# A change to a kernel

A Trainium2 kernel in Tile for eight cores. Each change is traced through the code before it is run; then its result is given, and at the end why.

## The inputs

From the reference program:

~~~python
kernel_name = 'mk_adj_ffn_d1_adj_r2_58df77'
~~~

The reference program's inputs, by name, type and shape, before any split over the cores:

~~~text
x: bfloat16 [3327, 256]
adj: bfloat16 [3327, 3327]
L0_gnn_W: bfloat16 [4, 64, 64]
L0_gnn_V: bfloat16 [4, 2, 64, 1]
L0_gnn_enc_bn_gamma: bfloat16 [256]
L0_gnn_enc_bn_beta: bfloat16 [256]
L0_gnn_enc_mlp_W: bfloat16 [256, 256]
L0_gnn_enc_mlp_b: bfloat16 [256]
L0_gnn_enc_mlp_bn_gamma: bfloat16 [256]
L0_gnn_enc_mlp_bn_beta: bfloat16 [256]
L0_gnn_dec_mlp_W: bfloat16 [256, 256]
L0_gnn_dec_mlp_b: bfloat16 [256]
L0_gnn_dec_mlp_bn_gamma: bfloat16 [256]
L0_gnn_dec_mlp_bn_beta: bfloat16 [256]
L0_ffn_Wg: bfloat16 [256, 8]
L0_ffn_bg: bfloat16 [8]
L0_ffn_W1: bfloat16 [8, 256, 1024]
L0_ffn_b1: bfloat16 [8, 1024]
L0_ffn_W2: bfloat16 [8, 1024, 256]
L0_ffn_b2: bfloat16 [8, 256]
~~~

## The kernel

This version passes the check below.

~~~python
import concourse.bass as bass
import concourse.tile as tile
from concourse import mybir
dt = mybir.dt
ALU = mybir.AluOpType
AF = mybir.ActivationFunctionType
BF, F32 = dt.bfloat16, dt.float32
N, F, H = 3327, 256, 4
NT = 26
L = 416
E = 8
FF = 1024
GROUPS = [list(range(8))]
ITS = [(0, 128), (128, 128), (256, 128), (384, 32)]
def input_shard_spec():
    return {}
def kernel(tc, ins, outs):
    nc = tc.nc
    V, S, G, T = nc.vector, nc.scalar, nc.gpsimd, nc.tensor
    out = outs[0]
    pid = nc.partition_id()
    i0 = pid * 384
    c0 = nc.s_assert_within(3072 + 32 * pid - (pid // 4), 3072, 3295,
                            skip_runtime_bounds_check_because="pid is in range(8)")
    x, adj = ins["x"], ins["adj"]
    from contextlib import ExitStack
    es = ExitStack()
    with es:
        es.enter_context(nc.allow_low_precision(reason="bf16 intermediates"))
        cst = es.enter_context(tc.sbuf_pool(name="cst", bufs=1))
        sm = es.enter_context(tc.sbuf_pool(name="sm", bufs=1))
        big = es.enter_context(tc.sbuf_pool(name="big", bufs=1))
        W1 = big.tile([128, E, 2, FF], BF, name="W1")
        Pg = tc.tile_pool(name="Pp", bufs=1, side="right")
        Pp = Pg.__enter__()
        P = Pp.tile([128, NT, H, L], BF, name="P")
        W2a = big.tile([128, 4, 8, F], BF, name="W2a")
        XA = [big.tile([128, NT, 128], BF, name=f"XA{c}") for c in range(2)]
        p0 = tc.sbuf_pool(name="p0", bufs=1)
        p0p = p0.__enter__()
        p00 = tc.sbuf_pool(name="p00", bufs=1)
        p00p = p00.__enter__()
        xl = cst.tile([128, 4, F], BF, name="xl")
        nc.sync.dma_start(out=xl[:, 0:3, :], in_=x[bass.ds(i0, 384), :].rearrange("(k p) f -> p k f", p=128))
        nc.sync.dma_start(out=xl[0:32, 3, :], in_=x[bass.ds(c0, 32), :])
        def load_adj(a, b):
            nc.sync.dma_start_transpose(out=P[:, a:b, 0, 0:384], in_=adj[bass.ds(i0, 384), a * 128:b * 128])
            nc.sync.dma_start_transpose(out=P[:, a:b, 0, 384:416], in_=adj[bass.ds(c0, 32), a * 128:b * 128])
        Wn = p0p.tile([128, 2, 64], BF, name="Wn")
        nc.scalar.dma_start(out=Wn[:], in_=ins["L0_gnn_W"].rearrange("(c r) d e -> (r d) c e", r=2))
        Vr = p00p.tile([128, 2, 2, 64], BF, name="Vr")
        Vv = ins["L0_gnn_V"].rearrange("(c r) w e o -> r c w (e o)", r=2)
        for r in range(2):
            nc.scalar.dma_start(out=Vr[64 * r:64 * r + 64], in_=Vv[r].unsqueeze(0).to_broadcast([64, 2, 2, 64]))
        names = ["enc_bn_gamma", "enc_bn_beta", "enc_mlp_b", "enc_mlp_bn_gamma", "enc_mlp_bn_beta",
                 "dec_mlp_b", "dec_mlp_bn_gamma", "dec_mlp_bn_beta"]
        rows = p0p.tile([128, 128], BF, name="rows")
        We = p0p.tile([128, 2, F], BF, name="We")
        Wd = p0p.tile([128, 2, F], BF, name="Wd")
        Wg = cst.tile([128, 2, E], BF, name="Wg")
        bgb = cst.tile([128, E], BF, name="bgb")
        b2 = cst.tile([E, F], BF, name="b2")
        ident = cst.tile([128, 128], BF, name="ident")
        inv256 = p0p.tile([128, 128], BF, name="inv256")
        Wf = p00p.tile([128, 2, 8], F32, name="Wf")
        Wbd = p0p.tile([128, 2, 128], BF, name="Wbd")
        zero = p0p.tile([128, 128], BF, name="zero")
        i256 = cst.tile([128, 1], BF, name="i256")
        mhalf = cst.tile([128, 32], F32, name="mhalf")
        ones1 = cst.tile([128, 1], BF, name="ones1")
        flags = cst.tile([128, 8], F32, name="flags")
        cnt = cst.tile([128, 1], F32, name="cnt")
        stl = sm.tile([128, 4, 6], F32, name="stl")
        mvl = sm.tile([128, 4, 2], F32, name="mvl")
        warm = sm.tile([128, 4], F32, name="warm")
        warmb = cst.tile([128, L], BF, name="warmb")
        V.memset(warmb[:], 0.0)
        def rsqrt(dst, src_var, eps):
            V.tensor_scalar(dst, src_var, eps, None, ALU.add)
            G.tensor_tensor(dst, dst, mhalf[:, 0:dst.shape[1]], op=ALU.pow)
        with tc.psum_pool(name="acc", bufs=1) as accp:
            acc = [accp.tile([128, 512], F32, name=f"acc{c}") for c in range(2)]
            sums = accp.tile([128, 4, H], F32, name="sums")
            ps = tc.psum_pool(name="ps", bufs=2)
            psp = ps.__enter__()
            order = tc.manual_schedule(engines={nc.tensor.engine, nc.vector.engine, nc.scalar.engine})
            order.__enter__()
            G.memset(ident[:], 0.0)
            G.affine_select(out=ident[:], in_=ident[:], compare_op=ALU.not_equal, fill=1.0,
                            base=0, pattern=[[-1, 128]], channel_multiplier=1)
            G.memset(Wbd[:], 0.0)
            V.memset(Wf[:], 0.0)
            V.memset(inv256[:], 1.0 / 256)
            V.memset(mvl[:], 1.0)
            V.memset(zero[:], 0.0)
            G.memset(i256[:], 1.0 / 256)
            G.memset(mhalf[:], -0.5)
            G.memset(ones1[:], 1.0)
            V.memset(flags[:], 1.0)
            V.memset(flags[:, 4:5], 0.0)
            V.memset(rows[:], 0.0)
            V.memset(warm[:], 0.0)
            for c in range(2):
                for r in range(2):
                    q = slice(64 * r, 64 * r + 64)
                    G.tensor_copy(Wbd[q, c, r * 64:r * 64 + 64], Wn[q, c, :])
            prod = p00p.tile([128, 2, 2, 64], F32, name="prod")
            wvf = p00p.tile([128, 2, 2], F32, name="wvf")
            for w in range(2):
                V.tensor_tensor(prod[:, :, w, :], Wn[:], Vr[:, :, w, :], op=ALU.mult)
            V.reduce_sum(wvf[:], prod[:], axis=mybir.AxisListType.X)
            for r in range(2):
                for c in range(2):
                    q = slice(64 * r, 64 * r + 64)
                    V.tensor_copy(Wf[q, c, 2 * c + r:8:4], wvf[q, c, :])
            Wfb = p00p.tile([128, 2, 8], BF, name="Wfb")
            V.tensor_copy(Wfb[:], Wf[:])
            xlT = cst.tile([128, 2, L], BF, name="xlT")
            tpl = [psp.tile([128, 512], BF, name=f"tpl{c}", tag="a") for c in range(2)]
            for c in range(2):
                for k, (l0, n) in enumerate(ITS):
                    T.transpose(tpl[c][:, l0:l0 + n], xl[:n, k, c * 128:(c + 1) * 128], ident[:n, :n])
                S.copy(xlT[:, c, :], tpl[c][:, 0:L])
            mwf = psp.tile([128, 8], F32, name="mwf", tag="b")
            for c in range(2):
                T.matmul(mwf[:], lhsT=inv256[:], rhs=Wfb[:, c, :], start=(c == 0), stop=(c == 1))
            for k, (l0, n) in enumerate(ITS):
                V.bn_stats(stl[:n, k, :], xl[:n, k, :])
            for k, (l0, n) in enumerate(ITS):
                V.bn_aggr(mvl[:n, k, :], stl[:n, k, :])
            rsl = sm.tile([128, 4], F32, name="rsl")
            tml = sm.tile([128, 4], F32, name="tml")
            V.tensor_scalar(tml[:], mvl[:, :, 1], 1e-5, None, ALU.add)
            S.sqrt(tml[:], tml[:])
            S.activation(warm[:], warm[:], AF.Tanh)
            Wfc = p00p.tile([128, 2, 2, 8], BF, name="Wfc")
            V.tensor_tensor(Wf[:], Wf[:], mwf[:].unsqueeze(1).to_broadcast([128, 2, 8]), op=ALU.subtract)
            V.tensor_copy(Wfc[:, 0], Wf[:])
            V.tensor_tensor(Wfc[:, 1], Wf[:], Wfc[:, 0], op=ALU.subtract)
            V.reciprocal(rsl[:], tml[:])
            fps = psp.tile([128, 4, 8], F32, name="fps", tag="b")
            for k, (l0, n) in enumerate(ITS):
                for i in range(4):
                    T.matmul(fps[:n, k, :], lhsT=xlT[:, i // 2, l0:l0 + n], rhs=Wfc[:, i % 2, i // 2, :],
                             start=(i == 0), stop=(i == 3))
            mw = psp.tile([128, F], F32, name="mw", tag="b")
            for c in range(2):
                T.matmul(mw[:, c * 128:c * 128 + 128], lhsT=inv256[:], rhs=Wbd[:, c, :], start=True, stop=True)
            fl = sm.tile([128, 2, 4, H], F32, name="fl")
            f1h = sm.tile([128, 4, H], BF, name="f1h")
            kn = ((slice(0, 3), 128), (slice(3, 4), 32))
            for kk, n in kn:
                V.tensor_tensor(fl[:n, 1, kk, :], fps[:n, kk, 4:8],
                                rsl[:n, kk].unsqueeze(2).to_broadcast([n, kk.stop - kk.start, H]), op=ALU.mult)
            F2 = sm.tile([128, NT, H], F32, name="F2")
            F2c = sm.tile([32, 8, H], F32, name="F2c")
            with tc.collective(replica_groups=GROUPS, shared_outs=[F2[:, 0:24, :], F2c[:]], sems=1) as cc:
                (r1,) = cc.sems
                i1 = cc.remote_dma_broadcast_einops(F2[:, 0:24, :], fl[:, 1, 0:3, :], remote_sem=r1, repeat="R p k f -> S p (R k) f")
                i1 += cc.remote_dma_broadcast_einops(F2c[:], fl[0:32, 1, 3, :], remote_sem=r1, repeat="R p f -> S p R f")
                cc.wait_inc(r1, i1, acquire=[F2[:, 0:24, :], F2c[:]])
            for kk, n in kn:
                V.tensor_tensor(f1h[:n, kk, :], fps[:n, kk, 0:4],
                                rsl[:n, kk].unsqueeze(2).to_broadcast([n, kk.stop - kk.start, H]), op=ALU.mult)
            F1b = p0p.tile([128, H, L], BF, name="F1b")
            for h in range(H):
                f1p = psp.tile([128, L], F32, name="f1p", tag="a")
                for k, (l0, n) in enumerate(ITS):
                    T.matmul(f1p[:, l0:l0 + n], lhsT=f1h[:n, k, h:h + 1].to_broadcast([n, 128]), rhs=ident[:n, :n],
                             start=True, stop=True)
                (S.copy if h % 2 else V.tensor_copy)(F1b[:, h, :], f1p[:])
            load_adj(0, 4)
            load_adj(4, 10)
            load_adj(10, 25)
            nc.sync.dma_start_transpose(out=P[:, 25:26, 0, 0:384], in_=adj[bass.ds(i0, 384), 3199:3327])
            nc.sync.dma_start_transpose(out=P[:, 25:26, 0, 384:416], in_=adj[bass.ds(c0, 32), 3199:3327])
            mws = p0p.tile([128, F], F32, name="mws")
            Wcf = p0p.tile([128, 2, F], F32, name="Wcf")
            Wcen = p0p.tile([128, 2, 2, F], BF, name="Wcen")
            S.copy(mws[:], mw[:])
            for c in range(2):
                o = slice(128 - c * 128, 256 - c * 128)
                q = slice(c * 128, c * 128 + 128)
                S.mul(Wcf[:, c, o], mws[:, o], -1.0)
                G.tensor_tensor(Wcf[:, c, q], Wbd[:, c, :], mws[:, q], op=ALU.subtract)
            XwL = p0p.tile([128, 2, 4, 128], BF, name="XwL")
            def emit_xw(k):
                l0, n = ITS[k]
                xw = psp.tile([128, F], F32, name="xw", tag="b")
                for i in range(4):
                    T.matmul(xw[:n, :], lhsT=xlT[:, i // 2, l0:l0 + n], rhs=Wcen[:, i % 2, i // 2, :],
                             start=(i == 0), stop=(i == 3))
                V.tensor_scalar(XwL[:n, :, k, :], xw[:n, :].rearrange("p (c f) -> p c f", c=2), rsl[:n, k:k + 1], None, ALU.mult)
            p00.__exit__(None, None, None)
            up = tc.sbuf_pool(name="up", bufs=3)
            upp = up.__enter__()
            Us = {}
            def emit_u(t):
                U = Us[t] = upp.tile([128, H, L], BF, name="U")
                for h in range(H):
                    V.tensor_scalar(U[:, h, :], F1b[:, h, :], F2[:, t, h:h + 1], None, ALU.add)
                S.activation(U[:], U[:], AF.Tanh, scale=0.5)
            def emit_exp(t):
                S.activation(Us[t][:], Us[t][:], AF.Exp, scale=0.5)
            def emit_mask(t):
                U = Us.pop(t)
                if t == 25:
                    G.memset(P[0:1, 25, 0, :], 0.0)
                V.tensor_tensor(P[:, t, 1:4], U[:, 1:4], P[:, t, 0:1, :].to_broadcast([128, 3, L]), op=ALU.mult)
                V.tensor_tensor(P[:, t, 0], U[:, 0], P[:, t, 0, :], op=ALU.mult)
            def emit_pe(t):
                for h in range(H):
                    c, r = h // 2, (h % 2) * 64
                    T.matmul(acc[c][r:r + 64, 0:L], lhsT=XA[c][:, t, r:r + 64], rhs=P[:, t, h, :],
                             start=(t == 0), stop=(t == NT - 1))
                for k, (l0, n) in enumerate(ITS):
                    for h in range(H):
                        T.matmul(sums[:n, k, h:h + 1], lhsT=P[:, t, h, l0:l0 + n], rhs=ones1[:],
                                 start=False, stop=(t == NT - 1), skip_group_check=True)
            for c in range(2):
                S.copy(Wcen[:, 0, c], Wcf[:, c, :])
            emit_u(0)
            for c in range(2):
                V.tensor_tensor(Wcen[:, 1, c], Wcf[:, c, :], Wcen[:, 0, c], op=ALU.subtract)
            emit_xw(0)
            emit_xw(1)
            emit_u(1)
            emit_exp(0)
            emit_xw(2)
            emit_xw(3)
            emit_u(2)
            emit_exp(1)
            XwC = [p0p.tile([32, 8, 128], BF, name=f"XwC{c}") for c in range(2)]
            with tc.collective(replica_groups=GROUPS, shared_outs=[XA[c][:, 0:24, :] for c in range(2)] +
                               [XwC[c][:] for c in range(2)], sems=1) as cc:
                (r2,) = cc.sems
                i2 = 0
                for c in range(2):
                    i2 += cc.remote_dma_broadcast_einops(XA[c][:, 0:24, :], XwL[:, c, 0:3, :], remote_sem=r2, repeat="R p k f -> S p (R k) f")
                    i2 += cc.remote_dma_broadcast_einops(XwC[c][:], XwL[0:32, c, 3, :], remote_sem=r2, repeat="R p f -> S p R f")
                cc.wait_inc(r2, i2, acquire=[XA[c][:, 0:24, :] for c in range(2)] + [XwC[c][:] for c in range(2)])
            for R in range(8):
                q = 32 * (R % 4)
                G.tensor_copy(F2[q:q + 32, 24 + R // 4, :], F2c[:, R, :])
                for c in range(2):
                    G.tensor_copy(XA[c][q:q + 32, 24 + R // 4, :], XwC[c][:, R, :])
            for i, n in enumerate(names):
                nc.sync.dma_start(out=rows[2 * i:2 * i + 2, :], in_=ins["L0_gnn_" + n][:].rearrange("(a b) -> a b", b=128))
            nc.sync.dma_start(out=rows[64:128, :], in_=ins["L0_ffn_b1"][:, :].rearrange("e (a b) -> (e a) b", b=128))
            nc.sync.dma_start(out=We[:], in_=ins["L0_gnn_enc_mlp_W"][:, :].rearrange("(a p) f -> p a f", p=128))
            nc.sync.dma_start(out=Wd[:], in_=ins["L0_gnn_dec_mlp_W"][:, :].rearrange("(a p) f -> p a f", p=128))
            nc.sync.dma_start(out=Wg[:], in_=ins["L0_ffn_Wg"][:, :].rearrange("(a p) f -> p a f", p=128))
            nc.sync.dma_start(out=bgb[:], in_=ins["L0_ffn_bg"][:].unsqueeze(0).to_broadcast([128, E]))
            nc.sync.dma_start(out=b2[:], in_=ins["L0_ffn_b2"][:, :])
            prm = cst.tile([128, 128], F32, name="prm")
            nb = cst.tile([128, 4], F32, name="nb")
            WbdT = cst.tile([128, 2, 128], BF, name="WbdT")
            WeT = cst.tile([128, 2, F], BF, name="WeT")
            WdT = cst.tile([128, 2, F], BF, name="WdT")
            Wgb = sm.tile([128, 2, E], F32, name="Wgb")
            Wgc = cst.tile([128, 2, 2, E], BF, name="Wgc")
            zs = sm.tile([128, 2], F32, name="zs")
            benc = sm.tile([128, 2], F32, name="benc")
            cen = sm.tile([128, 2], F32, name="cen")
            by0 = sm.tile([128, 2], F32, name="by0")
            eps5 = cst.tile([128, 1], F32, name="eps5")
            eps6 = cst.tile([128, 1], F32, name="eps6")
            G.memset(eps5[:], 1e-5)
            G.memset(eps6[:], 1e-6)
            def par(n, c):
                i = 2 * names.index(n) + c
                return prm[:, i:i + 1]
            def par2(n):
                i = 2 * names.index(n)
                return prm[:, i:i + 2]
            def prep0():
                V.tensor_copy(cnt[:], flags[:, bass.ds(pid, 1)])
                tp2 = psp.tile([128, 128], BF, name="tp2", tag="a")
                T.transpose(tp2[:], rows[:], ident[:])
                V.tensor_copy(prm[:], tp2[:])
                V.tensor_scalar(nb[:, 2:4], par2("dec_mlp_b"), -1.0, None, ALU.mult)
            def prep1():
                tp = psp.tile([128, 256], BF, name="tp", tag="a")
                for c in range(2):
                    T.transpose(tp[:, c * 128:(c + 1) * 128], Wbd[:, c, :], ident[:])
                V.tensor_copy(WbdT[:].rearrange("p a b -> p (a b)"), tp[:, 0:256])
            def prep2(src, dst):
                tp3 = psp.tile([128, 2, F], BF, name="tp3", tag="a")
                for a in range(2):
                    for c in range(2):
                        T.transpose(tp3[:, c, a * 128:(a + 1) * 128], src[:, a, c * 128:(c + 1) * 128], ident[:])
                V.tensor_copy(dst[:], tp3[:])
            def prep3():
                be1b = sm.tile([128, 2], BF, name="be1b")
                V.tensor_copy(be1b[:], par2("enc_bn_beta"))
                zb = psp.tile([128, 2], F32, name="zb", tag="a")
                for m in range(2):
                    for c in range(2):
                        T.matmul(zb[:, m:m + 1], lhsT=WeT[:, c, m * 128:(m + 1) * 128], rhs=be1b[:, c:c + 1],
                                 start=(c == 0), stop=(c == 1))
                V.tensor_tensor(benc[:], zb[:], par2("enc_mlp_b"), op=ALU.add)
                V.tensor_scalar(nb[:, 0:2], benc[:], -1.0, None, ALU.mult)
                V.tensor_scalar(cen[:], nb[:, 0:2], 0.0, None, ALU.max)
                V.tensor_scalar(zs[:], benc[:], 0.0, None, ALU.min)
                S.activation(zs[:], zs[:], AF.Exp)
            def prep4():
                V.tensor_tensor(cen[:], cen[:], zs[:], op=ALU.add)
                be2b = sm.tile([128, 2], BF, name="be2b")
                V.tensor_copy(be2b[:], par2("enc_mlp_bn_beta"))
                by = psp.tile([128, 2], F32, name="by", tag="a")
                for c in range(2):
                    T.matmul(by[:, c:c + 1], lhsT=WbdT[:, c, :], rhs=be2b[:, c:c + 1], start=True, stop=True)
                V.tensor_copy(by0[:], by[:])
            def prep5():
                mg = psp.tile([128, E], F32, name="mg", tag="a")
                for c in range(2):
                    T.matmul(mg[:], lhsT=inv256[:], rhs=Wg[:, c, :], start=(c == 0), stop=(c == 1))
                V.tensor_tensor(Wgb[:], Wg[:], mg[:].unsqueeze(1).to_broadcast([128, 2, E]), op=ALU.subtract)
                V.tensor_copy(Wgc[:, 0], Wgb[:])
                V.tensor_tensor(Wgc[:, 1], Wgb[:], Wgc[:, 0], op=ALU.subtract)
            preps = {12: prep0, 13: prep1, 14: lambda: prep2(We, WeT), 15: lambda: prep2(Wd, WdT), 16: prep3, 18: prep4, 19: prep5}
            T.matmul(sums[:].rearrange("p a b -> p (a b)"), lhsT=zero[:], rhs=zero[:, 0:16], start=True, stop=False,
                     skip_group_check=True)
            for t in range(NT):
                if 8 <= t < 24:
                    e = (t - 8) // 2
                    if t % 2 == 0:
                        G.tensor_copy(W1[0:1, e, 0, 0:1], P[0:1, t - 1, 0, 0:1])
                        nc.sync.dma_start(out=W1[:, e], in_=ins["L0_ffn_W1"][e].rearrange("(c p) f -> p c f", p=128))
                    elif e < 4:
                        G.tensor_copy(W2a[0:1, e, 0, 0:1], P[0:1, t - 1, 0, 0:1])
                        nc.sync.dma_start(out=W2a[:, e], in_=ins["L0_ffn_W2"][e].rearrange("(m p) f -> p m f", p=128))
                emit_mask(t)
                if t + 3 < NT:
                    emit_u(t + 3)
                if t + 2 < NT:
                    emit_exp(t + 2)
                if t in preps:
                    preps[t]()
                emit_pe(t)
            order.__exit__(None, None, None)
            up.__exit__(None, None, None)
            rec = sm.tile([128, 4, H], F32, name="rec")
            V.memset(rec[:], 1.0)
            V.tensor_scalar(rec[:, 0:3, :], sums[:, 0:3, :], 1e-30, None, ALU.max)
            V.tensor_scalar(rec[0:32, 3, :], sums[0:32, 3, :], 1e-30, None, ALU.max)
            V.reciprocal(rec[:], rec[:])
            rech = sm.tile([128, 2, 4, H], BF, name="rech")
            V.tensor_copy(rech[:, 0], rec[:])
            V.tensor_tensor(rech[:, 1], rec[:], rech[:, 0], op=ALU.subtract)
            Rb = cst.tile([128, 2, L], F32, name="Rb")
            XaT = cst.tile([128, 2, L], F32, name="XaT", tag="hf", bufs=1)
            for c in range(2):
                rbp = psp.tile([128, L], F32, name="rbp", tag="b")
                for k, (l0, n) in enumerate(ITS):
                    for r in range(2):
                        for w in range(2):
                            T.matmul(rbp[64 * r:64 * r + 64, l0:l0 + n],
                                     lhsT=rech[:n, w, k, 2 * c + r:2 * c + r + 1].to_broadcast([n, 64]),
                                     rhs=ident[:n, :n], start=(w == 0), stop=(w == 1))
                S.copy(Rb[:, c, :], rbp[:])
                V.tensor_tensor(XaT[:, c, :], acc[c][:, 0:L], Rb[:, c, :], op=ALU.mult)
            ps.__exit__(None, None, None)
        p0.__exit__(None, None, None)
        late = es.enter_context(tc.sbuf_pool(name="late", bufs=1))
        ps2 = es.enter_context(tc.psum_pool(name="ps2", bufs=1))
        order = tc.manual_schedule(engines={nc.tensor.engine, nc.vector.engine, nc.scalar.engine})
        order.__enter__()
        def keep_warm(n, tag):
            junk = ps2.tile([128, 512], F32, name="junk", tag=tag)
            for _ in range(n):
                T.matmul(junk[:, 0:L], lhsT=ident[:], rhs=warmb[:], start=True, stop=True)
        def load_table(func):
            S.activation(warm[:], warm[:], func)
        def bn_local(st, src, c):
            V.bn_stats(st[:, c, 0:6], src[:, 0:384])
            V.bn_stats(st[:, c, 6:12], src[:, 385:416])
            V.tensor_copy(st[:, c, 13:14], src[:, 384:385])
        def bn_tile(tagn):
            st = sm.tile([128, 2, 15], F32, name="st" + tagn)
            V.memset(st[:, :, 12:15], 0.0)
            for c in range(2):
                V.tensor_copy(st[:, c, 12:13], cnt[:])
            return st
        def bn_exchange(st, tagn):
            al = sm.tile([128, 2, 8, 15], F32, name="al" + tagn)
            with tc.collective(replica_groups=GROUPS, shared_outs=[al[:]], sems=1) as cc:
                (recv,) = cc.sems
                inc = cc.remote_dma_broadcast_einops(al[:], st[:], remote_sem=recv, repeat="R p c f -> S p c R f")
                cc.wait_inc(recv, inc, acquire=[al[:]])
            return al
        def bn_coeffs(al, gname, tagn, on_act):
            mvv = sm.tile([128, 2, 2], F32, name="mvv" + tagn)
            for c in range(2):
                V.bn_aggr(mvv[:, c, :], al[:, c].rearrange("p r f -> p (r f)"))
            sc = sm.tile([128, 2], F32, name="sc" + tagn)
            if on_act:
                S.activation(sc[:], mvv[:, :, 1], AF.Sqrt, bias=eps6[:])
                V.reciprocal(sc[:], sc[:])
            else:
                rsqrt(sc[:], mvv[:, :, 1], 1e-6)
            V.tensor_tensor(sc[:], sc[:], par2(gname), op=ALU.mult)
            return sc, mvv[:, :, 0]
        def bn_mean(sc, mv, tagn):
            sm_ = sm.tile([128, 2], F32, name="smn" + tagn)
            V.tensor_tensor(sm_[:], sc[:], mv, op=ALU.mult)
            return sm_
        def matvec(WT, xb, mps, c):
            for m in range(2):
                for mp in mps[m]:
                    T.matmul(mp[:], lhsT=WT[:, c, m * 128:(m + 1) * 128], rhs=xb[:, c, :], start=(c == 0), stop=(c == 1))
        def two_banks(tag, bufs):
            return [ps2.tile([128, L], F32, name="zz", tag=tag, bufs=bufs) for _ in range(2)]
        def exps(z, bias):
            ex = late.tile([128, L], F32, name="ex", tag="ex", bufs=2)
            S.activation(ex[:], z, AF.Exp, bias=bias)
            return ex
        st1 = bn_tile("1")
        st2_ = bn_tile("2")
        st3 = bn_tile("3")
        load_table(AF.Sqrt)
        for c in range(2):
            bn_local(st1, XaT[:, c, :], c)
        keep_warm(13, "gacc1")
        al1 = bn_exchange(st1, "1")
        sc1, mv1 = bn_coeffs(al1, "enc_bn_gamma", "1", True)
        load_table(AF.Exp)
        ncp = sm.tile([128, 2], F32, name="ncp")
        Xn = late.tile([128, 2, L], BF, name="Xn", tag="xb", bufs=2)
        Xr = late.tile([128, 2, L], F32, name="Xr", tag="xr", bufs=1)
        zz = [two_banks("mp", 4) for m in range(2)]
        for c in range(2):
            V.tensor_scalar(Xn[:, c, :], XaT[:, c, :], mv1[:, c:c + 1], sc1[:, c:c + 1], ALU.subtract, ALU.mult)
            matvec(WeT, Xn, zz, c)
        sm1 = bn_mean(sc1, mv1, "1")
        V.scalar_tensor_tensor(ncp[:], cen[:], -1.0, sm1[:], ALU.mult, ALU.subtract)
        for c in range(2):
            V.tensor_scalar(Xr[:, c, :], XaT[:, c, :], sc1[:, c:c + 1], ncp[:, c:c + 1], ALU.mult, ALU.add)
        keep_warm(4, "gacc1")
        exx = [exps(zz[m][0][:], benc[:, m:m + 1]) for m in range(2)]
        h2b = late.tile([128, 2, L], BF, name="h2b")
        hN = late.tile([128, 2, 4, 128], BF, name="hN")
        for c in range(2):
            rr = late.tile([128, L], F32, name="rr", tag="rr", bufs=2)
            V.scalar_tensor_tensor(rr[:], zz[c][1][:], nb[:, c:c + 1], Xr[:, c, :], ALU.max, ALU.add)
            V.scalar_tensor_tensor(h2b[:, c, :], exx[c][:], 1.0, rr[:], ALU.min, ALU.add)
            tn = ps2.tile([128, 4, 128], BF, name="tn", tag="tn", bufs=2)
            for k, (l0, n) in enumerate(ITS):
                T.transpose(tn[:n, k, :], h2b[:, c, l0:l0 + n], ident[:])
            if c == 0:
                S.copy(hN[:, c, 0, :], tn[:, 0, :])
                S.copy(hN[:, c, 1:3, :], tn[:, 1:3, :])
            else:
                S.copy(hN[:, c, 0:3, :], tn[:, 0:3, :])
            S.copy(hN[0:32, c, 3, :], tn[0:32, 3, :])
            if c == 0:
                keep_warm(2, "gacc1")
        keep_warm(3, "gacc1")
        hC = [late.tile([32, 8, 128], BF, name=f"hC{c}") for c in range(2)]
        XAv = [XA[c][:, 0:24, :].rearrange("p (r k) f -> p r k f", k=3) for c in range(2)]
        with tc.collective(replica_groups=GROUPS, shared_outs=[XA[c][:, 0:24, :] for c in range(2)] + [hC[c][:] for c in range(2)], sems=3) as cc:
            s0, s1, s2 = cc.sems
            i0_ = cc.remote_dma_broadcast_einops(XAv[0][:, :, 0, :], hN[:, 0, 0, :], remote_sem=s0, repeat="R p f -> S p R f")
            i1_ = cc.remote_dma_broadcast_einops(XAv[0][:, :, 1:3, :], hN[:, 0, 1:3, :], remote_sem=s1, repeat="R p k f -> S p R k f")
            i1_ += cc.remote_dma_broadcast_einops(hC[0][:], hN[0:32, 0, 3, :], remote_sem=s1, repeat="R p f -> S p R f")
            i2_ = cc.remote_dma_broadcast_einops(XA[1][:, 0:24, :], hN[:, 1, 0:3, :], remote_sem=s2, repeat="R p k f -> S p (R k) f")
            i2_ += cc.remote_dma_broadcast_einops(hC[1][:], hN[0:32, 1, 3, :], remote_sem=s2, repeat="R p f -> S p R f")
            cc.wait_inc(s0, i0_, acquire=[XAv[0][:, :, 0, :]])
            cc.wait_inc(s1, i1_, acquire=[XAv[0][:, :, 1:3, :], hC[0][:]])
            cc.wait_inc(s2, i2_, acquire=[XA[1][:, 0:24, :], hC[1][:]])
        for c in range(2):
            bn_local(st2_, h2b[:, c, :], c)
        al2 = bn_exchange(st2_, "2")
        gacc = [ps2.tile([128, 512], F32, name=f"gacc{c}", tag=f"gacc{c}") for c in range(2)]
        for c in range(2):
            for R in range(8):
                q = 32 * (R % 4)
                V.tensor_copy(XA[c][q:q + 32, 24 + R // 4, :], hC[c][:, R, :])
        def attend(c, ts, first, last):
            for t in ts:
                for r in (0, 64):
                    T.matmul(gacc[c][r:r + 64, 0:L], lhsT=XA[c][:, t, r:r + 64], rhs=P[:, t, 2 * c + r // 64, :],
                             start=(first and t == ts[0]), stop=(last and t == ts[-1]))
        attend(0, list(range(0, 24, 3)), True, False)
        attend(0, list(range(1, 24, 3)) + list(range(2, 24, 3)) + [24, 25], False, True)
        sc2, mv2 = bn_coeffs(al2, "enc_mlp_bn_gamma", "2", False)
        sm2 = bn_mean(sc2, mv2, "2")
        sm2b = sm.tile([128, 2, 2], BF, name="sm2b")
        V.tensor_copy(sm2b[:, :, 0], sm2[:])
        V.tensor_tensor(sm2b[:, :, 1], sm2[:], sm2b[:, :, 0], op=ALU.subtract)
        byp = ps2.tile([128, 2], F32, name="byp", tag="tn", bufs=2)
        byc = sm.tile([128, 3, 2], F32, name="bycs")
        Gn = late.tile([128, 2, L], BF, name="Gn", tag="xb", bufs=2)
        Yr = late.tile([128, 2, L], F32, name="Yr", tag="xr", bufs=1)
        Yc = late.tile([128, 2, L], BF, name="Yc", tag="xb", bufs=2)
        yps = {}
        def norm(c):
            V.scalar_tensor_tensor(Gn[:, c, :], gacc[c][:, 0:L], sc2[:, c:c + 1], Rb[:, c, :], ALU.mult, ALU.mult)
        def heads(c):
            yps[c] = two_banks("tn", 2)
            for yp in yps[c]:
                T.matmul(yp[:], lhsT=WbdT[:, c, :], rhs=Gn[:, c, :], start=True, stop=True)
        def head_elu(c):
            ex = exps(yps[c][1][:], byc[:, 0, c:c + 1])
            rr = late.tile([128, L], F32, name="rr", tag="rr", bufs=2)
            V.tensor_scalar(rr[:], yps[c][0][:], byc[:, 1, c:c + 1], byc[:, 2, c:c + 1], ALU.max, ALU.add)
            V.scalar_tensor_tensor(Yc[:, c, :], ex[:], 1.0, rr[:], ALU.min, ALU.add)
            V.scalar_tensor_tensor(Yr[:, c, :], ex[:], 1.0, rr[:], ALU.min, ALU.add)
        norm(0)
        attend(1, list(range(0, 13)), True, False)
        for c in range(2):
            for w in range(2):
                T.matmul(byp[:, c:c + 1], lhsT=WbdT[:, c, :], rhs=sm2b[:, c, w:w + 1], start=(w == 0), stop=(w == 1))
        V.tensor_tensor(byc[:, 0, :], by0[:], byp[:], op=ALU.subtract)
        V.tensor_scalar(byc[:, 1, :], byc[:, 0, :], -1.0, None, ALU.mult)
        V.tensor_scalar(byc[:, 2, :], byc[:, 0, :], -1.0, None, ALU.add)
        heads(0)
        head_elu(0)
        attend(1, list(range(13, 23)), False, False)
        zz = [two_banks("mp", 4) for m in range(2)]
        matvec(WdT, Yc, zz, 0)
        attend(1, list(range(23, 26)), False, True)
        norm(1)
        keep_warm(3, "gacc0")
        heads(1)
        keep_warm(6, "gacc0")
        head_elu(1)
        matvec(WdT, Yc, zz, 1)
        keep_warm(25, "gacc0")
        exx = [exps(zz[m][0][:], par("dec_mlp_b", m)) for m in range(2)]
        load_table(AF.Sqrt)
        h3 = cst.tile([128, 2, L], F32, name="h3", tag="hf", bufs=1)
        rrs = [late.tile([128, L], F32, name="rr", tag="rr", bufs=2) for c in range(2)]
        for c in range(2):
            V.scalar_tensor_tensor(rrs[c][:], zz[c][1][:], nb[:, 2 + c:3 + c], Yr[:, c, :], ALU.max, ALU.add)
        for c in range(2):
            V.scalar_tensor_tensor(h3[:, c, :], exx[c][:], 1.0, rrs[c][:], ALU.min, ALU.add)
        for c in range(2):
            bn_local(st3, h3[:, c, :], c)
        al3 = bn_exchange(st3, "3")
        sc3, mv3 = bn_coeffs(al3, "dec_mlp_bn_gamma", "3", True)
        sm3 = bn_mean(sc3, mv3, "3")
        sh3 = sm.tile([128, 2], F32, name="sh3")
        V.tensor_tensor(sh3[:], par2("dec_mlp_bn_beta"), sm3[:], op=ALU.subtract)
        Pg.__exit__(None, None, None)
        ff = es.enter_context(tc.tile_pool(name="ff", bufs=1, side="right"))
        TG = ((0, 256, (0, 1)), (256, 160, (2, 3)))
        x2 = ff.tile([128, 2, L], F32, name="x2")
        x2h = ff.tile([128, 2, L], BF, name="x2h")
        x2l = ff.tile([128, 2, L], BF, name="x2l")
        sq = ff.tile([128, 2, L], BF, name="sq")
        xfT = ff.tile([128, 2, L], BF, name="xfT")
        cT = ff.tile([E, L], BF, name="cT")
        cb = ff.tile([128, E, L], BF, name="cb")
        W2b = ff.tile([128, 4, 8, F], BF, name="W2b")
        def prepare(g):
            t0, tn_, ks = TG[g]
            sl = slice(t0, t0 + tn_)
            parts = ((slice(0, 2), 128),) if g == 0 else ((slice(0, 1), 128), (slice(1, 2), 32))
            loc = [(j, ITS[k][0], ITS[k][1]) for j, k in enumerate(ks)]
            for c in range(2):
                V.scalar_tensor_tensor(x2[:, c, sl], h3[:, c, sl], sc3[:, c:c + 1], xlT[:, c, sl], ALU.mult, ALU.add)
                S.activation(sq[:, c, sl], x2[:, c, sl], AF.Square, bias=sh3[:, c:c + 1])
                V.tensor_scalar(x2h[:, c, sl], x2[:, c, sl], sh3[:, c:c + 1], None, ALU.add)
            yield
            mq = ps2.tile([128, 2, 2], F32, name="mq", tag="tn", bufs=2)
            if g:
                V.memset(mq[:], 1.0)
            for i, src in enumerate((x2h, sq)):
                for j, l0, n in loc:
                    for c in range(2):
                        T.matmul(mq[:n, i, j:j + 1], lhsT=src[:, c, l0:l0 + n], rhs=i256[:], start=(c == 0), stop=(c == 1))
            for c in range(2):
                V.scalar_tensor_tensor(x2l[:, c, sl], x2[:, c, sl], sh3[:, c:c + 1], x2h[:, c, sl], ALU.add, ALU.subtract)
            mean = sm.tile([128, 2], F32, name=f"mean{g}")
            var = sm.tile([128, 2], F32, name=f"var{g}")
            rm = sm.tile([128, 2, 2], F32, name=f"rm{g}")
            V.tensor_copy(mean[:], mq[:, 0, :])
            V.tensor_tensor(var[:], mean[:], mean[:], op=ALU.mult)
            V.tensor_tensor(var[:], mq[:, 1, :], var[:], op=ALU.subtract)
            if g == 0:
                S.activation(rm[:, 0, :], var[:], AF.Sqrt, bias=eps5[:])
                load_table(AF.Exp)
            else:
                rsqrt(rm[:, 0, :], var[:], 1e-5)
            lgp = ps2.tile([128, 2, E], F32, name="lgp", tag="tn", bufs=2)
            for j, l0, n in loc:
                for c in range(2):
                    for i, (a, w) in enumerate(((x2h, 0), (x2h, 1), (x2l, 0))):
                        T.matmul(lgp[:n, j, :], lhsT=a[:, c, l0:l0 + n], rhs=Wgc[:, w, c, :],
                                 start=(c == 0 and i == 0), stop=(c == 1 and i == 2))
            yield
            if g == 0:
                V.reciprocal(rm[:, 0, :], rm[:, 0, :])
            rmh = sm.tile([128, 2, 2, 2], BF, name=f"rmh{g}")
            V.tensor_copy(rmh[:, 0, 0], rm[:, 0])
            V.tensor_tensor(rm[:, 1, :], rm[:, 0, :], mean[:], op=ALU.mult)
            V.tensor_tensor(rmh[:, 1, 0], rm[:, 0], rmh[:, 0, 0], op=ALU.subtract)
            V.tensor_copy(rmh[:, 0, 1], rm[:, 1])
            lg = sm.tile([128, 2, E], F32, name=f"lg{g}")
            top = sm.tile([128, 2, E], F32, name=f"top{g}")
            comb = sm.tile([128, 2, E], F32, name=f"comb{g}")
            msk = sm.tile([128, 2, E], F32, name=f"msk{g}")
            if g:
                V.memset(lg[:], 0.0)
            for kk, n in parts:
                nk = kk.stop - kk.start
                V.tensor_tensor(lg[:n, kk, :], lgp[:n, kk, :], rm[:n, 0, kk].unsqueeze(2).to_broadcast([n, nk, E]), op=ALU.mult)
            V.tensor_tensor(rmh[:, 1, 1], rm[:, 1], rmh[:, 0, 1], op=ALU.subtract)
            for kk, n in parts:
                nk = kk.stop - kk.start
                V.tensor_tensor(lg[:n, kk, :], lg[:n, kk, :], bgb[:n, :].unsqueeze(1).to_broadcast([n, nk, E]), op=ALU.add)
            yield
            rmp = [ps2.tile([128, 256], F32, name=f"rmp{i}", tag=("mp", "tn")[g], bufs=(4, 2)[g]) for i in range(2)]
            for i in range(2):
                for j, l0, n in loc:
                    for w in range(2):
                        T.matmul(rmp[i][:, l0 - t0:l0 - t0 + n], lhsT=rmh[:n, w, i, j:j + 1].to_broadcast([n, 128]), rhs=ident[:n, :n],
                                 start=(w == 0), stop=(w == 1))
            xts = []
            for c in range(2):
                xt = ff.tile([128, 256], F32, name="xt", bufs=2)
                V.scalar_tensor_tensor(xt[:, :tn_], x2[:, c, sl], sh3[:, c:c + 1], rmp[0][:, :tn_], ALU.add, ALU.mult)
                V.max(out=top[:, c, :], in_=lg[:, c, :])
                xts.append(xt)
            V.tensor_tensor(comb[:], lg[:], top[:, :, 0:1].to_broadcast([128, 2, E]), op=ALU.subtract)
            S.activation(comb[:], comb[:], AF.Exp)
            for c in range(2):
                V.tensor_tensor(xfT[:, c, sl], xts[c][:, :tn_], rmp[1][:, :tn_], op=ALU.subtract)
            V.tensor_tensor(msk[:], lg[:], top[:, :, 1:2].to_broadcast([128, 2, E]), op=ALU.is_ge)
            V.tensor_tensor(comb[:], comb[:], msk[:], op=ALU.mult)
            den = sm.tile([128, 2], F32, name=f"den{g}")
            V.reduce_sum(den[:], comb[:], axis=mybir.AxisListType.X)
            V.reciprocal(den[:], den[:])
            combb = sm.tile([128, 2, E], BF, name=f"combb{g}")
            V.tensor_tensor(combb[:], comb[:], den[:].unsqueeze(2).to_broadcast([128, 2, E]), op=ALU.mult)
            yield
            for e in range(E):
                cbp = ps2.tile([128, 256], F32, name="cbp", tag="tn", bufs=2)
                for j, l0, n in loc:
                    T.matmul(cbp[:, l0 - t0:l0 - t0 + n], lhsT=combb[:n, j, e:e + 1].to_broadcast([n, 128]), rhs=ident[:n, :n],
                             start=True, stop=True)
                S.copy(cb[:, e, t0:t0 + tn_], cbp[:, :tn_])
                yield
            tn = ps2.tile([E, 256], BF, name="tn3", tag="tn", bufs=2)
            for j, l0, n in loc:
                T.transpose(tn[:, l0 - t0:l0 - t0 + n], combb[:n, j, :], ident[:n, :n])
            S.copy(cT[:, t0:t0 + tn_], tn[:, :tn_])
            yield
        gA, gB = prepare(0), prepare(1)
        for step in range(6):
            next(gA)
            if step == 3:
                keep_warm(4, "gacc0")
        for e in range(4):
            G.tensor_copy(W2b[0:1, e, 0, 0:1], x2h[0:1, 1, 0:1])
            nc.sync.dma_start(out=W2b[:, e], in_=ins["L0_ffn_W2"][4 + e].rearrange("(m p) f -> p m f", p=128))
        ob = ff.tile([128, 4, F], BF, name="ob")
        oA = ff.tile([128, 16, F], BF, name="oA")
        oB = ff.tile([128, 8, F], BF, name="oB")
        oC = ff.tile([32, 8, F], BF, name="oC")
        for g, (t0, tn_, ks) in enumerate(TG):
            y = ps2.tile([128, 2, 256], F32, name=f"y{g}", tag=f"gacc{g}")
            pend = []
            def down(item, last):
                e, m, hT = item
                for c in range(2):
                    T.matmul(y[:, c, :tn_], lhsT=(W2a if e < 4 else W2b)[:, e % 4, m, c * 128:(c + 1) * 128], rhs=hT[:, :tn_],
                             start=(e == 0 and m == 0 and c == 0), stop=last, skip_group_check=True)
            for i in range(64):
                e, m = i // 8, i % 8
                up_ = ps2.tile([128, 256], F32, name="up_", tag="mp", bufs=4)
                for c in range(2):
                    T.matmul(up_[:, :tn_], lhsT=W1[:, e, c, m * 128:(m + 1) * 128], rhs=xfT[:, c, t0:t0 + tn_], start=(c == 0), stop=(c == 1))
                b1c = prm[:, 64 + i:65 + i]
                hr = ff.tile([128, 256], BF, name="hr", bufs=4)
                if i % 4 == 3:
                    V.tensor_scalar(hr[:, :tn_], up_[:, :tn_], b1c, 0.0, ALU.add, ALU.max)
                else:
                    S.activation(hr[:, :tn_], up_[:, :tn_], AF.Relu, bias=b1c)
                hT = ff.tile([128, 256], BF, name="hT", bufs=6)
                V.tensor_tensor(hT[:, :tn_], hr[:, :tn_], cb[:, e, t0:t0 + tn_], op=ALU.mult)
                pend.append((e, m, hT))
                if len(pend) > 3:
                    down(pend.pop(0), False)
                if g == 0 and i % 3 == 1 and i > 3:
                    next(gA, None)
                if g == 0 and i >= 6 and i % 4 == 2:
                    next(gB, None)
                if i == 60:
                    for c in range(2):
                        T.matmul(y[:, c, :tn_], lhsT=b2[:, c * 128:(c + 1) * 128], rhs=cT[:, t0:t0 + tn_], start=False, stop=False,
                                 skip_group_check=True)
            while pend:
                it = pend.pop(0)
                down(it, not pend)
            oT = ff.tile([128, 2, 256], BF, name="oT", bufs=2)
            for c in range(2):
                V.scalar_tensor_tensor(oT[:, c, :tn_], x2[:, c, t0:t0 + tn_], sh3[:, c:c + 1], y[:, c, :tn_], ALU.add, ALU.add)
            for j, k in enumerate(ks):
                l0, n = ITS[k]
                tnp = ps2.tile([128, F], BF, name="tno", tag="tn", bufs=2)
                for c in range(2):
                    T.transpose(tnp[:n, c * 128:(c + 1) * 128], oT[:, c, l0 - t0:l0 - t0 + n], ident[:])
                (S.copy if j else V.tensor_copy)(ob[:n, k, :], tnp[:n, :])
            if g == 0:
                with tc.collective(replica_groups=GROUPS, shared_outs=[oA[:]], sems=1) as cc:
                    inc1 = cc.remote_dma_broadcast_einops(oA[:], ob[:, 0:2, :], remote_sem=cc.sems[0], repeat="R p k f -> S p (R k) f")
                    cc.wait_inc(cc.sems[0], inc1, acquire=[oA[:]])
                nc.sync.dma_start(out=out[0:3072, :].rearrange("(r k p) f -> k p r f", k=3, p=128)[0], in_=oA[:, 0:16:2, :])
                nc.sync.dma_start(out=out[0:3072, :].rearrange("(r k p) f -> k p r f", k=3, p=128)[1], in_=oA[:, 1:16:2, :])
            else:
                with tc.collective(replica_groups=GROUPS, shared_outs=[oB[:], oC[:]], sems=1) as cc:
                    inc1 = cc.remote_dma_broadcast_einops(oB[:], ob[:, 2, :], remote_sem=cc.sems[0], repeat="R p f -> S p R f")
                    inc1 += cc.remote_dma_broadcast_einops(oC[:], ob[0:32, 3, :], remote_sem=cc.sems[0], repeat="R p f -> S p R f")
                    cc.wait_inc(cc.sems[0], inc1, acquire=[oB[:], oC[:]])
                nc.sync.dma_start(out=out[0:3072, :].rearrange("(r k p) f -> k p r f", k=3, p=128)[2], in_=oB[:])
                nc.scalar.dma_start(out=out[3072:3200, :].rearrange("(r p) f -> p r f", p=32), in_=oC[:, 0:4, :])
                nc.scalar.dma_start(out=out[3200:3231, :], in_=oC[1:32, 4, :])
                nc.scalar.dma_start(out=out[3231:3327, :].rearrange("(r p) f -> p r f", p=32), in_=oC[:, 5:8, :])
        order.__exit__(None, None, None)
~~~

## The check

Each version is built for the chip and then run in the instruction-level simulator with its race detector on. The run must end, and the outputs must be finite and agree with the reference within bounds. A version can fail by a data race, a semaphore race, a deadlock, NaN or inf, wrong values, a read of memory that it has not written, or a refusal by the build. The simulator fills memory that was never written with NaN and refuses most reads of bytes that still belong to an earlier tile. Tile gives a tile its slot at its first write; tiles of one tag take their slots in the order in which the code first writes them, while other ready work may be reordered; a deadlock over slots is found when the kernel is built.

## Change 1, to the kernel above

~~~diff
--- before.py
+++ after.py
@@ -526,7 +526,7 @@
         keep_warm(6, "gacc0")
         head_elu(1)
         matvec(WdT, Yc, zz, 1)
-        keep_warm(25, "gacc0")
+        keep_warm(34, "gacc0")
         exx = [exps(zz[m][0][:], par("dec_mlp_b", m)) for m in range(2)]
         load_table(AF.Sqrt)
         h3 = cst.tile([128, 2, L], F32, name="h3", tag="hf", bufs=1)
@@ -648,10 +648,10 @@
             S.copy(cT[:, t0:t0 + tn_], tn[:, :tn_])
             yield
         gA, gB = prepare(0), prepare(1)
-        for step in range(6):
+        for step in range(4):
             next(gA)
-            if step == 3:
-                keep_warm(4, "gacc0")
+            if step >= 2:
+                keep_warm((5, 7)[step - 2], "gacc0")
         for e in range(4):
             G.tensor_copy(W2b[0:1, e, 0, 0:1], x2h[0:1, 1, 0:1])
             nc.sync.dma_start(out=W2b[:, e], in_=ins["L0_ffn_W2"][4 + e].rearrange("(m p) f -> p m f", p=128))
@@ -659,41 +659,10 @@
         oA = ff.tile([128, 16, F], BF, name="oA")
         oB = ff.tile([128, 8, F], BF, name="oB")
         oC = ff.tile([32, 8, F], BF, name="oC")
-        for g, (t0, tn_, ks) in enumerate(TG):
-            y = ps2.tile([128, 2, 256], F32, name=f"y{g}", tag=f"gacc{g}")
-            pend = []
-            def down(item, last):
-                e, m, hT = item
-                for c in range(2):
-                    T.matmul(y[:, c, :tn_], lhsT=(W2a if e < 4 else W2b)[:, e % 4, m, c * 128:(c + 1) * 128], rhs=hT[:, :tn_],
-                             start=(e == 0 and m == 0 and c == 0), stop=last, skip_group_check=True)
-            for i in range(64):
-                e, m = i // 8, i % 8
-                up_ = ps2.tile([128, 256], F32, name="up_", tag="mp", bufs=4)
-                for c in range(2):
-                    T.matmul(up_[:, :tn_], lhsT=W1[:, e, c, m * 128:(m + 1) * 128], rhs=xfT[:, c, t0:t0 + tn_], start=(c == 0), stop=(c == 1))
-                b1c = prm[:, 64 + i:65 + i]
-                hr = ff.tile([128, 256], BF, name="hr", bufs=4)
-                if i % 4 == 3:
-                    V.tensor_scalar(hr[:, :tn_], up_[:, :tn_], b1c, 0.0, ALU.add, ALU.max)
-                else:
-                    S.activation(hr[:, :tn_], up_[:, :tn_], AF.Relu, bias=b1c)
-                hT = ff.tile([128, 256], BF, name="hT", bufs=6)
-                V.tensor_tensor(hT[:, :tn_], hr[:, :tn_], cb[:, e, t0:t0 + tn_], op=ALU.mult)
-                pend.append((e, m, hT))
-                if len(pend) > 3:
-                    down(pend.pop(0), False)
-                if g == 0 and i % 3 == 1 and i > 3:
-                    next(gA, None)
-                if g == 0 and i >= 6 and i % 4 == 2:
-                    next(gB, None)
-                if i == 60:
-                    for c in range(2):
-                        T.matmul(y[:, c, :tn_], lhsT=b2[:, c * 128:(c + 1) * 128], rhs=cT[:, t0:t0 + tn_], start=False, stop=False,
-                                 skip_group_check=True)
-            while pend:
-                it = pend.pop(0)
-                down(it, not pend)
+        ys = []
+        def emit_out(g):
+            t0, tn_, ks = TG[g]
+            y = ys[g]
             oT = ff.tile([128, 2, 256], BF, name="oT", bufs=2)
             for c in range(2):
                 V.scalar_tensor_tensor(oT[:, c, :tn_], x2[:, c, t0:t0 + tn_], sh3[:, c:c + 1], y[:, c, :tn_], ALU.add, ALU.add)
@@ -718,4 +687,43 @@
                 nc.scalar.dma_start(out=out[3072:3200, :].rearrange("(r p) f -> p r f", p=32), in_=oC[:, 0:4, :])
                 nc.scalar.dma_start(out=out[3200:3231, :], in_=oC[1:32, 4, :])
                 nc.scalar.dma_start(out=out[3231:3327, :].rearrange("(r p) f -> p r f", p=32), in_=oC[:, 5:8, :])
+        for g, (t0, tn_, ks) in enumerate(TG):
+            y = ps2.tile([128, 2, 256], F32, name=f"y{g}", tag=f"gacc{g}")
+            ys.append(y)
+            pend = []
+            def down(item, last):
+                e, m, hT = item
+                for c in range(2):
+                    T.matmul(y[:, c, :tn_], lhsT=(W2a if e < 4 else W2b)[:, e % 4, m, c * 128:(c + 1) * 128], rhs=hT[:, :tn_],
+                             start=(e == 0 and m == 0 and c == 0), stop=last, skip_group_check=True)
+            for i in range(64):
+                e, m = i // 8, i % 8
+                up_ = ps2.tile([128, 256], F32, name="up_", tag="mp", bufs=4)
+                for c in range(2):
+                    T.matmul(up_[:, :tn_], lhsT=W1[:, e, c, m * 128:(m + 1) * 128], rhs=xfT[:, c, t0:t0 + tn_], start=(c == 0), stop=(c == 1))
+                b1c = prm[:, 64 + i:65 + i]
+                hr = ff.tile([128, 256], BF, name="hr", bufs=6)
+                if i % 4 == 3 and (g or i >= 32):
+                    V.tensor_scalar(hr[:, :tn_], up_[:, :tn_], b1c, 0.0, ALU.add, ALU.max)
+                else:
+                    S.activation(hr[:, :tn_], up_[:, :tn_], AF.Relu, bias=b1c)
+                hT = ff.tile([128, 256], BF, name="hT", bufs=8)
+                V.tensor_tensor(hT[:, :tn_], hr[:, :tn_], cb[:, e, t0:t0 + tn_], op=ALU.mult)
+                pend.append((e, m, hT))
+                if len(pend) > 5:
+                    down(pend.pop(0), False)
+                if g == 0 and (i in (2, 3) or (i % 4 == 1 and i > 4)):
+                    next(gA, None)
+                if g == 0 and i >= 12 and i % 4 == 0:
+                    next(gB, None)
+                if g == 1 and i == 8:
+                    emit_out(0)
+                if i == 60:
+                    for c in range(2):
+                        T.matmul(y[:, c, :tn_], lhsT=b2[:, c * 128:(c + 1) * 128], rhs=cT[:, t0:t0 + tn_], start=False, stop=False,
+                                 skip_group_check=True)
+            while pend:
+                it = pend.pop(0)
+                down(it, not pend)
+        emit_out(1)
         order.__exit__(None, None, None)
~~~

### Trace

1. The hunks, in order.
   - `keep_warm(25, ...)` becomes `keep_warm(34, ...)`: PSUM tag `gacc0`, a junk tile.
   - `for step in range(6)` becomes `range(4)`, with `keep_warm((5, 7)[step - 2], "gacc0")` at steps 2 and 3. This sets how far generator `gA` has run before the FFN loop.
   - The output part moves into `emit_out(g)`, reading `ys[g]`. It is called at `g == 1 and i == 8` and after the loops.
   - The FFN loop has `hr` bufs 4 to 6, `hT` bufs 6 to 8 and `len(pend) > 5`. The Vector relu applies only when `g or i >= 32`, and `next(gA)` and `next(gB)` come at new values of i.

2. Junk matmuls. `junk` is a [128, 512] F32 tile, 2048 bytes, one bank, with `start=True, stop=True` over 0:416. It reads `ident` and `warmb`, both written at the beginning. At steps 2 and 3 the index `step - 2` is 0 or 1, which is inside the pair. The earlier holder of `gacc0` is the attention sum, last read by `norm(0)`, and older junk. The next holder is `y0`, first written by `down`. All of these precede or follow in code order, so the tag rotates with no cycle.

3. Space in `ff`. `hr` grows by 2 x 512 bytes and `hT` by 2 x 512, so 2048 bytes in all. The pool sits on the right side, where `P` (26 x 4 x 416 x 2 = 86528 bytes) was released. The ff tiles come to about 63 KiB: 9984 for x2 to xfT, 832, 6656, 16384, 2048, 8192, 4096, 4096, 2048 (oT), 2048 (xt), 3072 and 4096. It fits.

4. Slots of `hr` and `hT`. `hr` is consumed at once by the multiply into `hT`. `pend` reaches 6 entries before a pop, so at most six `hT` tiles wait and a seventh is being written, against 8 slots. The Tensor engine's `down` for item i-5 is emitted at trip i, before the write that needs its slot at trip i+3. No cycle appears.

5. `emit_out(0)` inside g=1. `y = ys[0]` is complete, since g=0 ended with `while pend`. At i=8 of g=1 the list already holds both entries. `y1` sits on `gacc1`, so a delayed read of `y0` on `gacc0` blocks nobody. `tno` uses tag `tn` with two slots; `gA` and `gB` are finished with that tag by then, which step 7 counts. `oT` has two slots for two calls. `tn_` and `t0` are local to the function, so g=0 uses 0 and 256 as before. The operands of the moved lines are unchanged.

6. The yields of `prepare`. Yield 1 follows the `x2h` writes, yield 2 the `lgp` matmuls, yield 3 the `lg` add, yield 4 the `combb` multiply. Then comes `for e in range(E)`, with `S.copy(cb[:, e, t0:t0 + tn_], cbp[:, :tn_])` and a yield each: calls 5 to 12 write `cb` for e = 0 to 7. Call 13 writes `cT`. In the former code six calls ran before the loop, so `cb[:, 0]` and `cb[:, 1]` were already written. With `range(4)` the calls stop after `combb` and `xfT`. `cb` has no write at all at that point.

7. The later calls. For `gA`, `i in (2, 3) or (i % 4 == 1 and i > 4)` gives as its first nine values 2, 3, 5, 9, 13, 17, 21, 25, 29. These are calls 5 to 13: e=0 at i=2, e=1 at 3, e=2 at 5, e=3 at 9, e=4 at 13, e=5 at 17, e=6 at 21, e=7 at 25, `cT` at 29. The reads of e=1 begin at i=8, of e=4 at i=32 and of e=7 at i=56, all later than their writes. For `gB`, i = 12, 16, ..., 60 is 13 calls; call 13 at i=60 writes the second half of `cT`. So `gB` is complete before g=1 reads `cb[:, e, 256:416]`. The b2 matmul of g=0 at i=60 reads the `cT` of `gA`, written at i=29.

8. Question: who writes `cb[:, 0, 0:256]` before trip i=0 reads it? Trip 0 has e=0, m=0, and issues `V.tensor_tensor(hT[:, :tn_], hr[:, :tn_], cb[:, e, t0:t0 + tn_], op=ALU.mult)`. Only afterwards does the `next(gA, None)` test run, and i=0 and i=1 fail it. At i=2 the multiply is emitted first and the `next` after it. Three reads of `cb[:, 0]`, at i = 0, 1 and 2, therefore precede its first write in code order.

9. Could an ordering rule move the write ahead? Vector and Scalar run under `tc.manual_schedule`, so their code order stands. Dependences follow the access history: with the read traced first, the later `S.copy` becomes a write after a read and is held behind the multiply. No read-after-write edge exists for trips 0 to 2. Trip 3 is the first to see written data.

10. What lies in those bytes? `cb` is a fresh tile of `ff`; no memset touches it. The ff pool reuses the region of `P`, which was closed with `Pg.__exit__`. So the bytes are either never written under `cb` or still those of the earlier tile. The `hT` of trips 0 to 2 would carry them through `down` into `y0`, starting with the matmul at e=0, m=0 that carries `start=True`.

11. The first hunk and `emit_out` add no further fault. The relu split `i % 4 == 3 and (g or i >= 32)` only moves work to `S.activation` with `AF.Relu` and a [128, 1] bias, a form already present. The Trainium skill on ScalarE says cheap functions such as relu are in every table set, so `Exp` loaded earlier stays usable.

12. Weighing. Slots, space, tags and the `gB` count hold. The reads of `cb[:, 0, 0:256]` at trips 0, 1 and 2 before the write at i=2 occur on every schedule. The expected first failure is the refused read of unwritten or foreign bytes at trip 0. A build-time complaint about a tile with no slot is a smaller chance, and NaN in the outputs smaller still.

Verdict before the run: it reads memory that it has not written, or goes out of bounds (chance of passing: 3 in 100).

### Result

The version read memory that it had not written, or went out of bounds.

~~~text
concourse.bass_interp.WorkerFailure: Worker process crashed during simulation: 1 (exit code 1), 2 (exit code 1), 3 (exit code 1), 4 (exit code 1), 5 (exit code 1), 6 (exit code 1), 7 (exit code 1)
Worker 1 raised RuntimeError: Attempt to read data for sbuf tensor cb_1686 (id: 144) accessed memory that's potentially conflicting with
- P_114 (line 36, id: 7)
(The other workers' errors are in this exception's `raised`, and on stderr.)
~~~

## Trying a fix

Step 8 found this fault: the message's cb_1686 is tile cb, read at trip 0 before call 5 of gA writes cb[:, 0, 0:256], and P_114 is the closed tile P beneath it. A repair must run call 5 before the FFN loop.

~~~diff
--- before.py
+++ after.py
@@ -653,4 +653,5 @@
             if step >= 2:
                 keep_warm((5, 7)[step - 2], "gacc0")
+        next(gA)
         for e in range(4):
             G.tensor_copy(W2b[0:1, e, 0, 0:1], x2h[0:1, 1, 0:1])
~~~

Call 5 now writes e=0 before trip 0. Calls 6 to 13 fall at i=2, 3, 5, 9, 13, 17, 21 and 25, so e=1 to e=7 and cT each come earlier than before, ahead of their reads. The extra call at i=29 returns None. The gB count stays 13. Tag tn holds one lgp across one cbp, within two slots. The remaining risk is a second fault in the moved output or deeper pend, which the crash hid. Chance of passing: 90 in 100.

The patched version passed the check.

The pass confirms that one `next(gA)` after the warm-up loop closes the refused read and that no second fault fails the check; the patched version was not run on a chip. It cures the fault. It gives up the overlap of call 5 with the FFN loop; calls 6 to 13 still run inside it. The moved output, the deeper `pend` and the junk counts passed only together. The try says that a repair must run call 5 before the FFN loop, which is stricter than the rule: a `next(gA)` inside trip 0, ahead of the multiply that reads `cb[:, 0, 0:256]`, would also put the write before its first read (not run).

## Why change 1 failed

The deciding rule, from the check, is that most reads of bytes still belonging to an earlier tile are refused, as this multiply's is; a write that stands later in code order cannot serve such a read. In the passing kernel `range(6)` protected these lines: calls 5 and 6 wrote e=0 and e=1 before the loop.

By the code a chip would be harmed: stale attention weights would scale `hT`, and `down` would add them into `y0` (not run).

The trace in hindsight. Steps 8 to 10 decided it.

Step 3 says "about 63 KiB"; its own terms, with `ob` at 2048 bytes and `cb` at 6656, add to 63552 bytes, which is 62.1 KiB. The conclusion that it fits stands.

Step 4 says "at most six `hT` tiles wait and a seventh is being written"; `pend` holds five when the multiply is issued, and the sixth is the one being written. Eight slots still suffice.

The yield counts of steps 6 and 7 hold for the failing version. In the patched version calls 6 to 13 of `gA` take the places of 5 to 12, from i=2 to i=25, and the call at i=29 finds the generator at its end. The first run settles step 10's either-or: the bytes still belonged to `P`. The patched version's pass shows no second fault behind the first.

To carry over. When fewer generator steps run before a loop and the rest run inside it, list which step writes each slice and compare its trip, and its place within the trip, with the first read; include trip 0.
